# A change to a kernel

A Trainium2 kernel in raw Bass. Each change is traced through the code before it is run; then its result is given, and at the end why.

## The inputs

From the reference program:

~~~python
kernel_name = 'mk_gnn_preln_d2_gnn_r8_6cdd21'
~~~

The reference program's inputs, by name, type and shape:

~~~text
x: float32 [6250, 128]
src: int32 [206250]
dst: int32 [206250]
L0_gnn_W1: float32 [128, 128]
L0_gnn_b1: float32 [128]
L0_gnn_W2: float32 [128, 128]
L0_gnn_b2: float32 [128]
L0_gnn_ln1_g: float32 [128]
L0_gnn_ln1_b: float32 [128]
L0_gnn_ln2_g: float32 [128]
L0_gnn_ln2_b: float32 [128]
L0_gnn_ei_w1: float32 [256, 64]
L0_gnn_ei_b1: float32 [64]
L0_gnn_ei_w2: float32 [64, 64]
L0_gnn_ei_b2: float32 [64]
L0_gnn_eu_w1: float32 [320, 128]
L0_gnn_eu_b1: float32 [128]
L0_gnn_eu_w2: float32 [128, 64]
L0_gnn_eu_b2: float32 [64]
L0_gnn_lne_g: float32 [64]
L0_gnn_lne_b: float32 [64]
L0_gnn_ew_w: float32 [64, 1]
L0_gnn_ew_b: float32 [1]
L1_gnn_W: float32 [256, 128]
L1_gnn_b: float32 [128]
~~~

## The kernel

This version passes the check below. Parts that the changes do not touch are left out, as marked.

~~~python
import concourse.bass as bass
from concourse import mybir
from contextlib import ExitStack
F32 = mybir.dt.float32
I32 = mybir.dt.int32
BF16 = mybir.dt.bfloat16
F16 = mybir.dt.float16
ALU = mybir.AluOpType
ACT = mybir.ActivationFunctionType
AXX = mybir.AxisListType.X
ds = bass.ds
SP = mybir.EngineType.SP
DVE = mybir.EngineType.DVE
POOL = mybir.EngineType.Pool
def build(nc, x, src, dst, W1, b1, W2, b2, ln1_g, ln1_b, ln2_g, ln2_b, ei_w1, ei_b1, ei_w2, ei_b2,
          eu_w1, eu_b1, eu_w2, eu_b2, lne_g, lne_b, ew_w, ew_b, L1_W, L1_b, out):
    P = 128
    N, D = x.shape
    E = src.shape[0]
    NT = -(-N // P)
    NPAD = NT * P
    FULL = N // NT
    REST = N - FULL * NT
    SUB = 4
    GE = SUB * P
    U = 4
    G = -(-E // (GE * U)) * U
    STEPS = G // U
    EPAD = G * GE
    GP = STEPS
    WIN = 32
    MAXR = N // WIN + 1
    NALL = NPAD + WIN
    SW = 32
    SMAXR = N // SW + 1
    HP = P // 2
    HT = NPAD // HP
    CW = 11
    CGE = 2 * P
    CG = 26
    CB = -(-E // (CGE * CG))
    CMAXR = N // CW + 1
    CT = 25
    CELLS = NT * CW
    CN = CG * CW
    QG = G * GE // CGE
    assert SUB * SW == P and STEPS % 2 == 1 and SUB * HT <= 512
    assert CB * CG <= QG and CB % 2 == 1 and CG % 2 == 0 and CGE <= 256
    ED = ei_w2.shape[0]
    WE = ED + WIN
    PR = ED + D
    K = G * SUB
    CREDIT = 4
    LN_EPS = 1e-5
    def done(i):
        return i + 1 + CREDIT
    ctx = ExitStack()
    with ctx:
        sb = lambda n, s, d=F32: ctx.enter_context(nc.sbuf_tensor(n, s, d))
        sem = lambda n: ctx.enter_context(nc.semaphore(n))
        dram = lambda n, s, d=F32: nc.dram_tensor(n, s, d, kind="Internal").ap()
        rel_d = dram("rel_d", (EPAD,))
        span_d = dram("span_d", (G,), I32)
        base_d = dram("base_d", (G,), I32)
        deg_d = dram("deg_d", (2, NPAD))
        srcp_d = dram("srcp_d", (EPAD,), BF16)
        kept_d = dram("kept_d", (G, P, SUB * D))
        cbase_d = dram("cbase_d", (QG,), I32)
        cspan_d = dram("cspan_d", (QG,), I32)
        cell_d = dram("cell_d", (P, K))
        x_d = dram("x_d", (NPAD, D))
        tab_p = dram("tab_p", (NPAD, ED + D))
        tab_q = dram("tab_q", (NALL, ED))
        tab_pr = dram("tab_pr", (NPAD, PR + D))
        tab_qs = dram("tab_qs", (NALL, PR))
        counts_sb = sb("counts", [P, NT * CN])
        x_sb = counts_sb[:, 0:NT * D].rearrange("p (t d) -> p t d", d=D)
        h_sb = sb("h_sb", [P, NT, D])
        area = counts_sb[:, NT * D:2 * NT * D]
        counts = counts_sb[:, :].bitcast(BF16).rearrange("p (b t n) -> p b t n", b=2, t=NT)
        big = area[:, :].rearrange("p (t d) -> p t d", d=D)
        rows_first = counts_sb[:, 0:2 * U * SUB * (ED + D)].rearrange("p (s u j f) -> p s u j f", s=2, u=U, j=SUB)
        rows_again = counts_sb[:, 0:2 * U * SUB * (PR + D)].rearrange("p (s u j f) -> p s u j f", s=2, u=U, j=SUB)
        assert 2 * U * SUB * (ED + D) <= NT * D and 2 * U * SUB * (PR + D) <= 2 * NT * D and WE <= P
        rows_kept = area[:, 0:2 * U * SUB * D].rearrange("p (s u e) -> p s u e", s=2, u=U)
        o1 = 2 * U * SUB * D
        hotp = area[:, o1:o1 + 2 * GE].bitcast(BF16).rearrange("p (s e) -> p s e", s=4)
        o2 = o1 + 2 * GE
        srcp_row = area[:, o2:o2 + 2 * GE].bitcast(BF16).rearrange("p (s e) -> p s e", s=4)
        assert o2 + 2 * GE <= NT * D
        spare = 2 * NT * D
        sw_ids = counts_sb[:, spare:spare + U * SUB * SW // 2].bitcast(F16).rearrange("p (w c) -> p w c", w=SW)
        spare += U * SUB * SW // 2
        dinv_h3 = counts_sb[:, spare:spare + 3 * HT // 2].bitcast(BF16).rearrange("p (k t) -> p k t", k=3)
        spare += 3 * HT // 2
        dinv_h = counts_sb[:, spare:spare + HT]
        rest_h = counts_sb[:, spare + HT:spare + 3 * HT].rearrange("p (k t) -> p k t", k=2)
        spare += 3 * HT
        fold = counts_sb[:, spare:spare + SW]
        spare += SW
        assert spare <= NT * CN and 3 * HT % 2 == 0
        pieces = sb("pieces", [P, 3 * NT * D // 2 + 2 * 2 * (P + CELLS + 1) // 2])
        h3 = pieces[:, 0:3 * NT * D // 2].bitcast(BF16).rearrange("p (k t d) -> p k t d", k=3, d=D)
        o4 = 3 * NT * D // 2
        hit_p = pieces[:, o4:o4 + 2 * P].bitcast(BF16).rearrange("p (s j n) -> p s j n", s=2, j=2)
        o4 += 2 * P
        hit_c = pieces[:, o4:o4 + 2 * (CELLS + 1)].bitcast(BF16).rearrange("p (s j n) -> p s j n", s=2, j=2)
        dist = pieces[:, 0:GE]
        o6 = GE
        win_hit = pieces[:, o6:o6 + U * SUB * SW // 2].bitcast(BF16).rearrange("p (w c) -> p w c", w=SW)
        o6 += U * SUB * SW // 2
        rel_h = pieces[:, o6:o6 + K // 2].bitcast(F16)
        o6 += K // 2
        hotw = pieces[:, o6:o6 + 2 * U * SUB * SW].rearrange("p (s w c) -> p s w c", s=2, w=SW)
        o6 += 2 * U * SUB * SW
        parts = pieces[:, o6:o6 + 2 * U * D].rearrange("p (s f) -> p s f", s=2)
        o6 += 2 * U * D
        folded = pieces[:, o6:o6 + 2 * U * SW].rearrange("p (s w) -> p s w", s=2)
        o6 += 2 * U * SW
        junk = pieces[:, o6:o6 + U * SUB * HT].rearrange("p (j t) -> p j t", j=U * SUB)
        o6 += U * SUB * HT
        o5 = 0
        rel_rows = pieces[:, o5:o5 + 2 * U * GE].rearrange("p (s u e) -> p s u e", s=2, u=U)
        o5 += 2 * U * GE
        rel_row = rel_rows[ED:WE, :, :, :]
        srct = sb("srct", [P, K])
        iota_t = sb("iota_t", [P, HT])
        neg_p = sb("neg_p", [P, 1])
        s_off = sb("s_off", [P, 1])
        wd = sb("wd", [P, U * SUB])
        wr = sb("wr", [P, U * SUB])
        acc = sb("acc", [P, NALL])
        rel = sb("rel", [P, K])
        ew = sb("ew", [P, K])
        rawz = sb("rawz", [P, K])
        tmpb = sb("tmpb", [P, K])
        idx = sb("idx", [P, 2, U * SUB], I32)
        o_idx = 3 * NT * D // 2 - K
        idx_all = pieces[:, o_idx:o_idx + K].bitcast(I32)
        o9 = 3 * NT * D // 2
        hot = pieces[:, o9:o9 + U * SUB * WIN].rearrange("p (w c) -> p w c", w=WIN)
        o9 += U * SUB * WIN
        win = tmpb[:, 0:2 * U * PR].rearrange("p (s u f) -> p s u f", s=2, u=U)
        wu = sb("wu", [ED, D])
        wts = sb("wts", [P, U, SUB, 2])
        st16 = sb("st16", [P, U * SUB, 6])
        zw16 = sb("zw16", [P, U * SUB])
        zl16 = sb("zl16", [P, U * SUB])
        v16 = sb("v16", [P, U * SUB])
        t16 = sb("t16", [P, U * SUB])
        stage = sb("stage", [P, 2, P])
        tT = pieces[:, o5:o5 + U * GE].rearrange("p (u e) -> p u e", u=U)
        o5 += U * GE
        te = pieces[:, o9:o9 + 2 * SUB * ED].rearrange("p (s j f) -> p s j f", s=2, j=SUB)
        o9 += 2 * SUB * ED
        uT = pieces[:, o5:o5 + 2 * GE].rearrange("p (s e) -> p s e", s=2)
        o5 += 2 * GE
        assert o5 <= o_idx and o6 <= o_idx and o9 <= 3 * NT * D // 2 + 2 * P + 2 * (CELLS + 1) and 2 * U * PR <= K
        base_sb = sb("base_sb", [1, QG], I32)
        cell_ids = sb("cell_ids", [P, CELLS + 1], F16)
        part_ids = sb("part_ids", [P, P], BF16)
        staged_sums = sb("staged_sums", [P, 2, CN])
        iota_row0 = sb("iota_row0", [P, WIN])
        iota_row = sb("iota_row", [P, WIN])
        iota_i = sb("iota_i", [P, WIN], I32)
        iota_c = sb("iota_c", [P, 1], I32)
        iota_col0 = sb("iota_col0", [P, 1])
        iota_col = sb("iota_col", [P, 1])
        ident = sb("ident", [P, P])
        neg_top = sb("neg_top", [1, 1])
        rounds_sb = sb("rounds_sb", [1, 6], I32)
        s1 = sb("s1", [P, NT])
        s2 = sb("s2", [P, NT])
        dinv = sb("dinv", [P, NT])
        cinv = sb("cinv", [P, NT])
        w_pq = sb("w_pq", [P, 2 * ED])
        w1 = sb("w1", [P, D])
        w2 = sb("w2", [P, D])
        u12 = sb("u12", [P, 2 * D])
        u3 = sb("u3", [ED, D])
        l1a = sb("l1a", [P, D])
        l1b = sb("l1b", [P, D])
        rowv = sb("rowv", [P, 7, D])
        eub1 = sb("eub1", [P, 1])
        wz = sb("wz", [P, ED + 1])
        wv = sb("wv", [P, ED + 1])
        wl4 = sb("wl4", [P, SUB, ED])
        wwb = sb("wwb", [ED, P])
        pq_bias = sb("pq_bias", [P, 2 * ED])
        eiw = sb("eiw", [ED, ED])
        eib2 = sb("eib2", [ED, 2])
        eub2 = sb("eub2", [ED, 1])
        ewT = sb("ewT", [ED, P])
        ezT = sb("ezT", [ED, P])
        euwT = sb("euwT", [ED, P])
        lvec = sb("lvec", [ED, 4])
        ewb = sb("ewb", [P, 1])
        ewl = sb("ewl", [P, 1])
        zb = sb("zb", [P, 1])
        hsgw = sb("hsgw", [P, 1])
        ones = sb("ones", [ED, P])
        prod = sb("prod", [ED, 2])
        eps_ln = sb("eps_ln", [P, 1])
        pb = lambda n: ctx.enter_context(nc.psum_tensor(n, [P, 512], F32))
        pt = [pb("pt0"), pb("pt1")]
        pu = [pb("pu0"), pb("pu1")]
        pz = [pb("pz0"), pb("pz1")]
        pd = [pb("pd0"), pb("pd1")]
        s_load = sem("loaded")
        s_store = sem("stored")
        s_pool = sem("pool_step")
        s_dve = sem("dve_step")
        s_act = sem("act_step")
        s_pe = sem("pe_step")
        s_idx = sem("idx_copied")
        s_gat = [[sem(f"rows_in{s}_{u}") for u in range(U)] for s in range(2)]
        s_win = [[sem(f"window_in{s}_{u}") for u in range(U)] for s in range(2)]
        s_hotT = sem("hotT_ready")
        s_hot = sem("hot_ready")
        s_t = sem("t_done")
# ... lines 221 to 281 left out
        all_sems = [s_load, s_store, s_pool, s_dve, s_act, s_pe, s_idx, *sum(s_gat, []), *sum(s_win, []), s_hotT, s_hot, s_t,
# ... lines 283 to 288 left out
        assert sorted(s.num for s in all_sems) == list(range(all_sems[0].num, all_sems[0].num + len(all_sems)))
# ... lines 290 to 311 left out
        cells_i = pieces[:, 0:CELLS + 1].bitcast(I32)
        parts_i = pieces[:, CELLS + 1:CELLS + 1 + P].bitcast(I32)
        o7 = CELLS + 1 + P
        iota_ti = pieces[:, o7:o7 + HT].bitcast(I32)
        sw_i = pieces[:, o7 + HT:o7 + HT + U * SUB * SW].bitcast(I32)
        assert o7 + HT + U * SUB * SW <= 2 * GE + GROW
        ROUND = 1.5 * 2.0 ** 23
        gdst_i = acc[0:GP, 0:GROW].bitcast(I32)
        grel_q = acc[0:GP, 0:GROW]
        gdst = acc[0:GP, GROW:2 * GROW]
        gsrc_i = acc[0:GP, 2 * GROW:3 * GROW].bitcast(I32)
# ... lines 323 to 333 left out
        assert o8 <= o_idx
        gsrcp = tmpb[0:GP, 0:GROW // 2].bitcast(BF16)
        cell_cols = rawz
        span_row = ew[0:1, 0:G].bitcast(I32)
# ... lines 338 to 340 left out
        gint = s2[0:GP, 0:2 * U].bitcast(I32)
        cint = s2[0:GP, 8:8 + 2 * QS].bitcast(I32)
# ... lines 343 to 358 left out
        with nc.Block() as block:
            @block.gpsimd
            def _(pool):
# ... lines 362 to 370 left out
                nc.gpsimd.iota(iota_ti, pattern=[[1, HT]], base=0, channel_multiplier=0).then_inc(s_pool, 1)
# ... lines 372 to 375 left out
                nc.gpsimd.iota(sw_i, pattern=[[1, SW], [0, U * SUB]], base=0, channel_multiplier=0).then_inc(s_pool, 1)
# ... lines 377 to 420 left out
            def _(act):
# ... lines 422 to 462 left out
                for f in range(0, 4 * NF):
                    dest = (idx_all, srct, rel, cell_cols)[f // NF]
# ... lines 465 to 529 left out
            def _(dve):
# ... lines 531 to 541 left out
                nc.vector.tensor_reduce(fold, ident[:, :].rearrange("p (j w) -> p w j", w=SW), axis=AXX, op=ALU.add)
# ... lines 543 to 548 left out
                rel_link(nc.vector.tensor_reduce(gmin, v, axis=AXX, op=ALU.min))
                rel_link(nc.vector.tensor_reduce(gmax, v, axis=AXX, op=ALU.max))
# ... lines 551 to 592 left out
                src_link(nc.vector.tensor_scalar(gq, gsrc, 1.0 / HT, None, ALU.mult))
# ... lines 594 to 602 left out
                src_link(nc.vector.scalar_tensor_tensor(gt, gq, -float(HT), gsrc, ALU.mult, ALU.add))
# ... lines 604 to 606 left out
                src_link(nc.vector.scalar_tensor_tensor(gt, gneg, float(HT), gt, ALU.mult, ALU.add))
                biased(5)
                src_link(nc.vector.tensor_tensor(gsrcp, gq, gneg, ALU.subtract))
                relq_link = chain(dve, s_relq)
                relc = gdst.rearrange("p (q e) -> p q e", e=CGE)
                biased(6)
                relq_link(nc.vector.tensor_reduce(cmin, relc, axis=AXX, op=ALU.min))
                biased(7)
                relq_link(nc.vector.tensor_reduce(cmax, relc, axis=AXX, op=ALU.max))
                biased(8)
                for q in range(QS):
                    relq_link(nc.vector.tensor_scalar(grel_q[:, q * CGE:(q + 1) * CGE], relc[:, q, :], cmin[:, q:q + 1],
                                                      None, ALU.subtract))
                biased(9)
                relq_link(nc.vector.tensor_tensor(cmax, cmax, cmin, ALU.subtract))
                relq_link(nc.vector.tensor_tensor(cbase.rearrange("p (u h) -> p u h", u=U),
                                                  cmin.rearrange("p (u h) -> p u h", u=U),
                                                  gmin.unsqueeze(2).broadcast_to([GP, U, QS // U]), ALU.add))
                relq_link(nc.vector.tensor_copy(cint[:, 0:QS], cbase))
                relq_link(nc.vector.tensor_copy(cint[:, QS:2 * QS], cmax))
                biased(10)
                biased(11)
                biased(12)
                nc.vector.tensor_tensor(eib2[:, 1:2], eib2[:, 0:1], eub2[:, :], ALU.add).then_inc(s_dve, 1)
                nc.vector.tensor_tensor(lvec[:, 3:4], lvec[:, 0:1], lvec[:, 2:3], ALU.mult).then_inc(s_dve, 1)
                dve.wait_ge(s_dve, 2)
                nc.vector.tensor_copy(prod[:, 0:1], lvec[:, 3:4])
                nc.vector.tensor_scalar(wwb[:, :], ones[:, :], lvec[:, 2:3], None, ALU.mult)
                nc.vector.tensor_scalar(ewT[:, ED:P], ones[:, 0:P - ED], eib2[:, 0:1], None, ALU.mult)
                nc.vector.tensor_scalar(ezT[:, ED:P], ones[:, 0:P - ED], eib2[:, 1:2], None, ALU.mult)
                nc.vector.tensor_tensor(prod[:, 1:2], lvec[:, 1:2], lvec[:, 2:3], ALU.mult)
                dve.wait_ge(s_t, 1)
                nc.vector.tensor_copy(ewT[:, 0:ED], pd[0][0:ED, 0:ED])
                nc.vector.tensor_copy(ezT[:, 0:ED], pd[0][0:ED, 0:ED])
                nc.vector.tensor_copy(euwT[:, :], pd[0][0:ED, 256:256 + P]).then_inc(s_dve, 1)
                dve.wait_ge(s_t, 2)
                nc.vector.tensor_copy(wu[:, :], pd[1][0:ED, 0:D])
                for j in range(SUB):
                    nc.vector.tensor_copy(wl4[:, j, :], pd[1][:, 256:256 + ED])
                nc.vector.tensor_tensor(zb[:, :], ewb[:, :], pd[1][:, 141:142], ALU.add)
                nc.vector.tensor_tensor(ewl[:, :], ewb[:, :], pd[1][:, 128:129], ALU.add)
                nc.vector.tensor_copy(wz[:, :], pd[1][:, 160:160 + ED + 1])
                nc.vector.tensor_copy(wv[:, ED:ED + 1], pd[1][:, 136:137])
                nc.vector.tensor_scalar(hsgw[:, :], pd[1][:, 140:141], 0.5, None, ALU.mult)
                nc.vector.tensor_tensor(eub1[:, :], eub1[:, :], pd[1][:, 144:145], ALU.add)
                dve.wait_ge(s_load, 32)
                link = chain(dve, s_pe)
                link(nc.vector.tensor_reduce(rounds_sb[:, 0:1], span_row, axis=AXX, op=ALU.max))
                link(nc.vector.tensor_scalar(rounds_sb[:, 1:2], rounds_sb[:, 0:1], 5, None, ALU.arith_shift_right))
                link(nc.vector.tensor_scalar(rounds_sb[:, 2:3], rounds_sb[:, 1:2], 1, None, ALU.add))
                link(nc.vector.tensor_reduce(rounds_sb[:, 4:5], base_sb[:, :], axis=AXX, op=ALU.max))
                top = neg_top[0:1, 0:1]
                link(nc.vector.tensor_copy(top, rounds_sb[:, 4:5]))
                link(nc.vector.tensor_scalar(top, top, -float(CW // 2), 1.0 / CW, ALU.add, ALU.mult))
                link(nc.vector.tensor_scalar(top, top, ROUND, ROUND, ALU.add, ALU.subtract))
                link(nc.vector.tensor_scalar(top, top, 1.0, None, ALU.add))
                link(nc.vector.tensor_copy(rounds_sb[:, 3:4], top))
        end_stage()
        rounds = nc.values_load(rounds_sb[0:1, 2:3], min_val=1, max_val=MAXR)
        count_rounds = nc.values_load(rounds_sb[0:1, 3:4], min_val=1, max_val=CMAXR)
        def reset_windows(clear_weights=False, clear_rows=0):
            with nc.Block() as block:
                @block.sync
                def _(sp):
                    sp.dma_start(base_sb[:, 0:G], base_d.rearrange("(o g) -> o g", o=1)).then_inc(s_load, 16)
                    sp.wait_ge(s_load, 16)
                @block.vector
                def _(dve):
                    nc.vector.tensor_copy(iota_row[:, :], iota_row0[:, :])
                    nc.vector.tensor_copy(iota_col[:, :], iota_col0[:, :])
                    nc.vector.memset(s_off[:, :], 0.0)
                    if clear_weights:
                        nc.vector.memset(ew[:, :], 0.0)
                    if clear_rows:
                        nc.vector.memset(acc[0:clear_rows, 0:NPAD], 0.0)
            end_stage()
        def next_windows(dve, link):
            link(nc.vector.tensor_scalar(iota_row[:, :], iota_row[:, :], float(WIN), None, ALU.add))
            link(nc.vector.tensor_scalar(iota_col[:, :], iota_col[:, :], float(WIN), None, ALU.add))
            link(nc.vector.tensor_scalar(base_sb[:, 0:G], base_sb[:, 0:G], WIN, NPAD, ALU.add, ALU.min))
        def keep_rows(sp, rows, it, par, k, u, keep):
            sp.wait_ge(s_gat[par][u], 16 * SUB * (k + 1))
# ... lines 689 to 702 stand in the diff
                        pool.nop(nofuse=True)
                        pool.wait_ge(s_keep[par][u], 16 * k)
                        pool.nop(nofuse=True)
                    for j in range(SUB):
                        pool.indirect_dma_start(
                            out=rows[:, par, u, j, 0:width], out_offset=None, in_=table,
                            in_offset=bass.IndirectOffsetOnAxis(ap=idx[:, par, u * SUB + j:u * SUB + j + 1], axis=0)
                        ).then_inc(s_gat[par][u], 16)
            step(0, 0, 0, True)
            step(1, 1, 0, True)
# ... lines 713 to 719 stand in the diff
        def edge_round(update):
            width = PR if update else ED
            rows = rows_again if update else rows_first
            gtab, wtab = (tab_pr, tab_qs) if update else (tab_p, tab_q)
            used = s_u if update else s_t
            LINKS = 8
            with nc.Block() as block:
                @block.sync
                def _(sp):
                    def windows_of(it, par, k, u, firsts):
                        i = it * U + u
                        sp.dma_start(rel_row[:, par, u, :],
                                     rel_d[ds(i * GE, GE)].rearrange("(o e) -> o e", o=1)
                                     .broadcast_to([WIN, GE])).then_inc(s_win[par][u], 16)
                        sp.dma_start(win[ED:WE, par, u, 0:width], wtab[ds(firsts[u], WIN), :]
                                     ).then_inc(s_win[par][u], 16)
                    def first_windows(it, par):
                        firsts = bases_of(SP, it)
                        for u in range(U):
                            windows_of(it, par, 0, u, firsts)
                    def step(it, par, k):
                        firsts = bases_of(SP, it + 1)
                        for u in range(U):
                            keep_rows(sp, rows, it - 1, 1 - par, k - 1 + par, u, width)
                            sp.wait_ge(used, done((it - 1) * U + u))
                            windows_of(it + 1, 1 - par, k + par, u, firsts)
                    first_windows(0, 0)
                    first_windows(1, 1)
                    if not update:
                        rows_of = lambda d_: d_.rearrange("(p t) f -> p t f", t=NT)
                        sp.dma_start(rows_of(tab_pr)[:, :, 0:ED], big[:, :, 0:ED]).then_inc(s_store, 16)
                        sp.dma_start(rows_of(tab_qs[0:NPAD, :])[:, :, 0:ED], big[:, :, ED:2 * ED]).then_inc(s_store, 16)
                    with sp.Fori(0, (STEPS - 3) // 2) as q:
                        step(2 * q + 1, 1, q)
                        step(2 * q + 2, 0, q + 1)
                    step(STEPS - 2, 1, STEPS // 2 - 1)
                    for u in range(U):
                        keep_rows(sp, rows, STEPS - 2, 1, STEPS // 2 - 1, u, width)
                    for u in range(U):
                        keep_rows(sp, rows, STEPS - 1, 0, STEPS // 2, u, width)
                    if not update:
                        sp.wait_ge(s_store, 32)
                    for u in range(U):
                        sp.wait_ge(s_keep[0][u], 16 * (STEPS // 2 + 1))
                        sp.wait_ge(s_keep[1][u], 16 * (STEPS // 2))
                @block.gpsimd
                def _(pool):
                    gather_rows(pool, rows, gtab, width + D, used)
                @block.vector
                def _(dve):
                    def hotT_of(it, par, k, u):
                        i = it * U + u
                        dve.wait_ge(s_win[par][u], 32 * (k + 1))
                        dve.wait_ge(s_z, done(i - U))
                        nc.vector.tensor_scalar(
                            tT[ED:WE, u, :], rel_row[:, par, u, :],
                            iota_col[ED:WE, 0:1], None, ALU.is_equal).then_inc(s_hotT, 1)
                    def take_z(it, par, u):
                        i = it * U + u
                        if update:
                            dve.wait_ge(s_z, done(i))
                            z = pz[u % 2][:, 0:SUB * (ED + 1)].rearrange("p (j f) -> p j f", f=ED + 1)
                            for j in range(SUB):
                                nc.vector.bn_stats(st16[:, u * SUB + j, :], z[:, j, 0:ED])
                            nc.vector.tensor_copy(zw16[:, u * SUB:(u + 1) * SUB], z[:, :, ED]).then_inc(s_zcp, 1)
                        else:
                            dve.wait_ge(s_z, done(i))
                            dve.wait_ge(s_zcp, done(i - 2))
                            q = pz[u % 2][:, 0:SUB * ED].rearrange("p (j f) -> p j f", f=ED)
                            nc.vector.tensor_tensor(te[:, u % 2, :, :], rows[:, par, u, :, 0:ED], q, ALU.add
                                                    ).then_inc(s_t, 1)
                            dve.wait_ge(s_t, done(i))
                            nc.vector.scalar_tensor_tensor(te[:, u % 2, :, :].rearrange("p j f -> p (j f)"),
                                                           te[:, u % 2, :, :].rearrange("p j f -> p (j f)"), 0.0,
                                                           wl4[:, :, :].rearrange("p j f -> p (j f)"),
                                                           ALU.max, ALU.mult).then_inc(s_relu, 1)
                            dve.wait_ge(s_relu, done(i))
                            dve.wait_ge(s_sig, done(it - 1))
                            nc.vector.tensor_reduce(zl16[:, u * SUB:(u + 1) * SUB], te[:, u % 2, :, :],
                                                    axis=AXX, op=ALU.add).then_inc(s_zcp, 1)
# ... lines 800 to 819 left out
                    def hot_of(it):
                        dve.wait_ge(s_sum, done(it * U - 1))
                        nc.vector.tensor_tensor(
                            hot[:, :, :], iota_row[:, :].unsqueeze(2).broadcast_to([P, WIN, U * SUB]),
                            rel[:, ds(it * U * SUB, U * SUB)].unsqueeze(1).broadcast_to([P, WIN, U * SUB]),
                            ALU.is_equal).then_inc(s_hot, 1)
                    def keep_weights(it):
                        dve.wait_ge(s_sig, done(it))
                        nc.vector.tensor_copy(rawz[:, ds(it * U * SUB, U * SUB)],
                                              wts[:, :, :, 0].rearrange("p u j -> p (u j)")).then_inc(s_kept, 1)
                    def add(it, u, first):
                        i = it * U + u
                        a = acc[0:2, ds(first, WIN)]
# ... lines 833 to 836 left out
                    def step(it, par, k, behind, last):
                        if behind > 1:
                            keep_weights(it - 2)
                            firsts = bases_of(DVE, it - 2)
                        for u in range(U):
                            if update and not (last and u >= U - 2):
                                if u + 2 < U:
                                    hotT_of(it, par, k, u + 2)
                                else:
                                    hotT_of(it + 1, 1 - par, k + par, u + 2 - U)
                            take_z(it, par, u)
                            if behind > 1:
                                add(it - 2, u, firsts[u])
                            if behind > 0 and u == 0:
                                hot_of(it - 1)
                            if behind > 0 and update and u == 1:
                                scale(it - 1)
                        if update:
                            variance(it)
# ... lines 856 to 865 left out
                    with dve.Fori(0, (STEPS - 3) // 2) as q:
                        step(2 * q + 2, 0, q + 1, 2, False)
                        step(2 * q + 3, 1, q + 1, 2, False)
                    step(STEPS - 1, 0, STEPS // 2, 2, True)
                    if update:
                        scale(STEPS - 1)
                    for it in (STEPS - 2, STEPS - 1):
                        keep_weights(it)
                        firsts = bases_of(DVE, it)
                        for u in range(U):
                            add(it, u, firsts[u])
                            if it < STEPS - 1 and u == 0:
                                hot_of(it + 1)
                @block.tensor
                def _(pe):
                    def t_of(it, par, k, u):
                        i = it * U + u
                        pe.wait_ge(s_relu, done(i - 2))
                        pe.wait_ge(s_gat[par][u], 16 * SUB * (k + 1))
                        pe.nop(nofuse=True)
# ... lines 886 to 890 left out
                        pe.nop(nofuse=True)
# ... lines 892 to 928 left out
                    def q_of(it, par, k, u):
# ... lines 930 to 932 left out
                        pe.wait_ge(s_gat[par][u], 16 * SUB * (k + 1))
                        pe.nop(nofuse=True)
# ... lines 935 to 938 left out
                    def step(it, par, k, first, last):
                        for u in range(U):
                            if not update:
                                q_of(it, par, k, u)
                            elif u < U - 1:
                                t_of(it, par, k, u + 1)
                                z_of(it, u)
                                u_of(it, par, u + 1)
                            elif not last:
                                t_of(it + 1, 1 - par, k + par, 0)
                                z_of(it, u)
                                u_of(it + 1, 1 - par, 0)
                            else:
                                z_of(it, u)
                        if not first:
                            for u in range(U):
                                degree_of(it - 1, u)
# ... lines 956 to 961 left out
                    with pe.Fori(0, (STEPS - 3) // 2) as q:
                        step(2 * q + 1, 1, q, False, False)
                        step(2 * q + 2, 0, q + 1, False, False)
                    step(STEPS - 2, 1, STEPS // 2 - 1, False, False)
                    step(STEPS - 1, 0, STEPS // 2, False, True)
                    for u in range(U):
                        degree_of(STEPS - 1, u)
                @block.scalar
                def _(act):
# ... lines 971 to 1005 left out
                    def step(it, par, k, first, last=False):
                        for u in range(U):
                            if not update and u + 2 < U:
                                hotT_by_distance(it, par, k, u + 2)
                            elif not update and not last:
                                hotT_by_distance(it + 1, 1 - par, k + par, u + 2 - U)
                            if update:
                                relus(it, u)
                            if update and u == 0 and not first:
                                root_of(it - 1)
                            if u == 2 and not first:
                                weights_of(it - 1)
# ... lines 1018 to 1022 left out
                    with act.Fori(0, (STEPS - 3) // 2) as q:
                        step(2 * q + 1, 1, q, False)
                        step(2 * q + 2, 0, q + 1, False)
                    step(STEPS - 2, 1, STEPS // 2 - 1, False)
                    step(STEPS - 1, 0, STEPS // 2, False, True)
                    if update:
                        root_of(STEPS - 1)
                    weights_of(STEPS - 1)
# ... lines 1031 to 1042 left out
        def sum_kept_round(x_again=False):
# ... lines 1044 to 1052 left out
            def two_by_two(eng, step):
                step(0, 0, 0, 0, STEPS)
                with eng.Fori(0, (STEPS - 3) // 2) as q:
                    step(2 * q + 1, 1, q, 1, STEPS)
                    step(2 * q + 2, 0, q + 1, 1, STEPS)
                step(STEPS - 2, 1, (STEPS - 3) // 2, 1, 2)
                step(STEPS - 1, 0, (STEPS - 1) // 2, 1, 1)
            with nc.Block() as block:
                @block.sync
                def _(sp):
                    def load(it, par):
                        for q in range(PAIRS):
                            sp.wait_ge(s_sq, done(it * PAIRS + q - 2 * PAIRS))
                            for h in range(2):
                                sp.dma_start(srcp_row[h * HP:(h + 1) * HP, par * PAIRS + q, :],
                                             srcp_d[ds((it * U + 2 * q + h) * GE, GE)].rearrange("(o e) -> o e", o=1)
                                             .broadcast_to([HP, GE])).then_inc(s_win[par][q], 16)
                        for u in range(U):
                            i = it * U + u
                            sp.wait_ge(s_sum, sums_to(i - 2 * U))
                            sp.dma_start(rows_kept[:, par, u, :], kept_d[ds(i, 1), :, :].rearrange("o p f -> (o p) f")
                                         ).then_inc(s_gat[par][u], 16)
                    def step(it, par, k, before, left):
                        if left > 1:
                            load(it + 1, 1 - par)
# ... lines 1078 to 1085 left out
                def _(act):
# ... lines 1087 to 1105 left out
                    def stage_folded(it, par):
                        act.wait_ge(s_fold, done(it))
                        act.wait_ge(s_acc, done((it - 2) * U + U - 1 + U))
                        nc.scalar.activation(folded[:, par, :], fold_bank[par][:, 0:U * SW], ACT.Copy).then_inc(s_staged, 1)
                    def step(it, par, k, before, left):
                        if before:
                            stage_parts(it - 1, 1 - par)
                        if left > 2:
                            one_hots(it + 2, par, k + 1)
                        if before:
                            stage_folded(it - 1, 1 - par)
# ... lines 1117 to 1119 left out
                    stage_parts(STEPS - 1, 0)
                    stage_folded(STEPS - 1, 0)
                @block.tensor
                def _(pe):
# ... lines 1124 to 1126 left out
                    def look(it, par):
                        for q in range(PAIRS):
# ... lines 1129 to 1132 left out
                            for j in range(SUB):
                                for k in range(3):
                                    for h in range(2):
                                        mm = nc.tensor.matmul(looked[2 * q + h][:, j * HT:(j + 1) * HT],
# ... lines 1137 to 1141 left out
                    def sums(it, par, k):
                        pe.wait_ge(s_hot, done(it))
                        pe.wait_ge(s_stage, done(it - 2))
                        for u in range(U):
                            pe.wait_ge(s_gat[par][u], 16 * (k + 1))
                            for j in range(SUB):
                                nc.tensor.matmul(parts_bank[par][j * SW:(j + 1) * SW, u * D:(u + 1) * D],
# ... lines 1149 to 1151 left out
                    def fold_windows(it, par):
                        pe.wait_ge(s_stage, done(it))
                        pe.wait_ge(s_staged, done(it - 2))
                        for u in range(U):
                            mm = nc.tensor.matmul(fold_bank[par][:, u * SW:(u + 1) * SW], parts[:, par, u * D:(u + 1) * D],
                                                  fold, start=True, stop=True)
                        mm.then_inc(s_fold, 1)
                    def step(it, par, k, before, left):
                        if left > 1:
                            look(it + 1, 1 - par)
                        sums(it, par, k)
                        if before:
                            fold_windows(it - 1, 1 - par)
                    look(0, 0)
                    two_by_two(pe, step)
                    fold_windows(STEPS - 1, 0)
                @block.vector
                def _(dve):
# ... lines 1170 to 1172 left out
                    link(nc.vector.tensor_scalar(rel_h, rel[:, :], s_off[:, 0:1], 2.0 * SW, ALU.subtract, ALU.min))
                    def window_hits(it):
                        dve.wait_ge(s_hot, done(it - 1))
                        nc.vector.tensor_tensor(win_hit, sw_ids,
                                                rel_h[:, ds(it * NS, NS)].unsqueeze(1).broadcast_to([P, SW, NS]),
                                                ALU.is_equal).then_inc(s_hit, 1)
                    def pick(it, u):
# ... lines 1180 to 1182 left out
                        for j in range(SUB):
                            last = nc.vector.scalar_tensor_tensor(
                                junk[:, u * SUB + j, :], iota_t[:, :], srct[:, ds(i * SUB + j, 1)],
                                looked[u][:, j * HT:(j + 1) * HT], ALU.is_equal, ALU.mult,
                                accum_out=wd[:, u * SUB + j:u * SUB + j + 1])
                        last.then_inc(s_pick, 1)
                    def weigh(it):
                        dve.wait_ge(s_pick, done(it * U + U - 1))
                        nc.vector.tensor_tensor(wr[:, :], wd[:, :], ew[:, ds(it * NS, NS)], ALU.mult).then_inc(s_w, 1)
                    def hot_of(it, par):
# ... lines 1193 to 1195 left out
                        nc.vector.tensor_tensor(hotw[:, par, :, :], win_hit,
                                                wr[:, :].unsqueeze(1).broadcast_to([P, SW, NS]),
                                                ALU.mult).then_inc(s_hot, 1)
                    def step(it, par, k, before, left):
                        window_hits(it)
                        for u in range(U):
                            pick(it, u)
                        weigh(it)
                        hot_of(it, par)
                    two_by_two(dve, step)
                @block.gpsimd
                def _(pool):
# ... lines 1208 to 1210 left out
                    def step(it, par, k, before, left):
                        pool.wait_ge(s_staged, done(it))
                        firsts = bases_of(POOL, it)
                        for u in range(U):
                            i = it * U + u
                            a = acc[:, ds(firsts[u], SW)]
                            pool.wait_ge(s_acc, done(i - 1 + U))
                            nc.gpsimd.tensor_tensor(a, a, folded[:, par, u * SW:(u + 1) * SW],
                                                    ALU.add).then_inc(s_acc, 1)
                    two_by_two(pool, step)
            end_stage()
            with nc.Block() as block:
                @block.vector
                def _(dve):
                    nc.vector.tensor_scalar(s_off[:, :], s_off[:, :], float(SW), None, ALU.add)
                    nc.vector.tensor_scalar(base_sb[:, 0:G], base_sb[:, 0:G], SW, NPAD, ALU.add, ALU.min)
            end_stage()
        def count_round():
# ... lines 1229 to 1231 left out
            with nc.Block() as block:
                @block.vector
                def _(dve):
# ... lines 1235 to 1241 left out
                    with dve.Fori(0, CB) as b:
                        for g in range(CG):
                            i = b * CG + g
                            dve.wait_ge(s_built, done(i - 2))
                            for j in range(2):
                                nc.vector.tensor_scalar(hit_p[:, g % 2, j, :], part_ids[:, :],
                                                        ew[:, ds(i * 2 + j, 1)], None, ALU.is_equal)
                                last = nc.vector.tensor_scalar(hit_c[:, g % 2, j, :], cell_ids[:, :],
                                                               code[:, ds(i * 2 + j, 1)], None, ALU.is_equal)
                            last.then_inc(s_hit, 1)
                @block.tensor
                def _(pe):
# ... lines 1254 to 1281 left out
                    with pe.Fori(1, CB // 2) as q:
# ... lines 1283 to 1287 left out
                def _(act):
# ... lines 1289 to 1310 left out
                    with act.Fori(1, CB // 2) as q:
# ... lines 1312 to 1316 left out
                def _(pool):
                    pool.sem_inc(s_acc, CREDIT + CG)
                    def batch(b, par):
                        pool.wait_ge(s_staged, done(b))
                        for g0 in range(0, CG, U):
                            n = min(U, CG - g0)
                            firsts = nc.values_load_multi_w_load_instructions(
                                base_sb[0:1, ds(b * CG + g0, n)], engines=(POOL,), min_val=0, max_val=NPAD)[1]
                            for g in range(g0, g0 + n):
                                a = acc[:, ds(firsts[g - g0], CW)]
# ... lines 1327 to 1329 left out
                    with pool.Fori(0, CB // 2) as q:
# ... lines 1331 to 1540 left out
        def finish_second():
            staged_, turned_, rest_, lanes, (mean_, gap_, var_, rstd_, shift_, *_) = room(area)
            code = tmpb
            with nc.Block() as block:
# ... lines 1545 to 1594 left out
                def _(dve):
# ... lines 1596 to 1616 left out
                    nc.vector.tensor_tensor(ew[:, :], idx_all, srct[:, :], ALU.subtract).then_inc(s_upper, 1)
# ... lines 1618 to 1717 left out
        def finish_last():
            staged_ = room(pieces)[0]
            norms, scales_ = s1, s2
            with nc.Block() as block:
# ... lines 1722 to 1730 left out
                def _(dve):
# ... lines 1732 to 1739 left out
                    def sum_squares(c):
                        a, n = CHUNKS[c]
                        dve.wait_ge(s_sq, c + 1)
                        nc.vector.tensor_reduce(norms[:, a:a + n], h_sb[:, a:a + n, :], axis=AXX, op=ALU.add).then_inc(s_stats, 1)
# ... lines 1744 to 1801 left out
        def transpose_project(source, weight=None, width=D, into=None, add=False, to_acc=False):
# ... lines 1803 to 1806 left out
            assert FULLS % 2 == 0 and FULLS > 2 and width <= P
            def slots(row, n):
                return row[:, 0:n * P].rearrange("p (t f) -> p t f", f=P)
            with nc.Block() as block:
                @block.tensor
                def _(pe):
# ... lines 1813 to 1832 left out
                    with pe.Fori(0, FULLS // 2 - 1) as q:
# ... lines 1834 to 1845 left out
                def _(dve):
                    dve.sem_inc(s_dve, CREDIT)
                    def one(b, par, n):
                        dve.wait_ge(s_pe, done(b))
                        if to_acc:
                            nc.vector.tensor_copy(
                                acc[:, 0:NPAD].rearrange("f (p t) -> f t p", t=NT)[:, ds(b * TB, n), :],
# ... lines 1853 to 1856 left out
                    with dve.Fori(0, FULLS // 2) as q:
# ... lines 1858 to 1862 left out
                def _(act):
# ... lines 1864 to 1866 left out
                    def fetch(b, par, n):
                        act.wait_ge(s_pe, done(b - 2))
                        act.nop(nofuse=True)
                        nc.scalar.activation(slots(staged[:, par, :], n), source[:, ds(b * TB, n), :],
                                             ACT.Copy).then_inc(s_stage, 1)
                    def take(b, par, n):
                        if not to_acc:
                            act.wait_ge(s_u, done(b))
                            act.nop(nofuse=True)
                            nc.scalar.activation(into[:, ds(b * TB, n), 0:width],
# ... lines 1877 to 1879 left out
                    with act.Fori(0, FULLS // 2 - 1) as q:
# ... lines 1881 to 1891 left out
        def degrees():
            with nc.Block() as block:
                @block.sync
                def _(sp):
# ... lines 1896 to 1899 left out
                    for h in range(2):
                        sp.dma_start(dinv_h[h * HP:(h + 1) * HP, :],
                                     deg_d[0, :].rearrange("(p t) -> p t", t=HT)).then_inc(s_load, 16)
# ... lines 1903 to 1924 left out
        def aggregate(x_again=False):
# ... lines 1926 to 1928 left out
            with nc.Fori(0, rounds):
                sum_kept_round(x_again)
        reset_windows(clear_weights=True, clear_rows=2)
        with nc.Fori(0, rounds):
# ... lines 1933 to 1936 left out
        with nc.Fori(0, rounds):
# ... lines 1938 to 1940 left out
        with nc.Fori(0, count_rounds):
# ... lines 1942 to 1962 left out
~~~

## The check

Each version is built for the chip and then run in the instruction-level simulator with its race detector on. The run must end, and the outputs must be finite and agree with the reference within bounds. A version can fail by a data race, a semaphore race, a deadlock, NaN or inf, wrong values, a read of memory that it has not written, or a refusal by the build. The simulator fills memory that was never written with NaN and refuses most reads of bytes that still belong to an earlier tile. The race detector takes semaphore waits and drains, with what follows from them, as order. Queue order serves between TensorE's matmuls and transposes, except in the row-tile case below; on another engine it does not order a compute instruction's write after an earlier compute instruction's read, whatever the distance. It also counts as data races, when nothing orders them, two engines on one PSUM bank and 32-partition quadrant, reads included; two matmuls from different row tiles of one tiling mode into one bank and quadrant; and two Pool instructions in which different Q7 cores both read or both write the same 16 partitions, the cores being counted from each operand's start partition. A wait on an engine's compute instruction covers its earlier compute instructions. Most reads of SBUF or PSUM bytes last written under another tensor's name are refused, padding included.

## Change 1, to the kernel above

~~~diff
--- before.py
+++ after.py
@@ -689,14 +689,13 @@
             sp.dma_start(kept_d[ds(it * U + u, 1), :, :].rearrange("o p (j d) -> (o p) j d", d=D),
                          rows[:, par, u, :, keep:keep + D]).then_inc(s_keep[par][u], 16)
         def gather_rows(pool, rows, table, width, free):
-            def step(it, par, k, first):
-                if not first:
-                    for u in range(U):
-                        pool.wait_ge(s_gat[par][u], 16 * SUB * k)
+            def step(it, par, k, first, pairs=2):
+                if par == 0:
+                    n = pairs * U * SUB
+                    nc.gpsimd.tensor_copy(idx[:, 0:pairs, :].rearrange("p s c -> p (s c)"),
+                                          idx_all[:, ds(it * U * SUB, n)]).then_inc(s_idx, 1)
+                    pool.wait_ge(s_idx, k + 1)
                     pool.nop(nofuse=True)
-                nc.gpsimd.tensor_copy(idx[:, par, :], idx_all[:, ds(it * U * SUB, U * SUB)]).then_inc(s_idx, 1)
-                pool.wait_ge(s_idx, it + 1)
-                pool.nop(nofuse=True)
                 for u in range(U):
                     if not first:
                         pool.wait_ge(free, done((it - 2) * U + u))
@@ -713,7 +712,7 @@
             with pool.Fori(0, (STEPS - 3) // 2) as q:
                 step(2 * q + 2, 0, q + 1, False)
                 step(2 * q + 3, 1, q + 1, False)
-            step(STEPS - 1, 0, STEPS // 2, False)
+            step(STEPS - 1, 0, STEPS // 2, False, 1)
         def bases_of(eng, it):
             return nc.values_load_multi_w_load_instructions(
                 base_sb[0:1, ds(it * U, U)], engines=(eng,), min_val=0, max_val=NALL - WIN)[1]
~~~

### Trace

1. The diff, in order.
 - Hunk 1, signature: `step` in `gather_rows` gains `pairs=2`.
 - Hunk 1, removal: for a non-first step, four waits `pool.wait_ge(s_gat[par][u], 16 * SUB * k)` go, together with their nop. They stood in front of the index copy.
 - Hunk 1, copy: one `tensor_copy` per step into `idx[:, par, :]` (16 columns) becomes one per `par == 0` step into `idx[:, 0:pairs, :]` (32 columns, both slots). It reads `idx_all[:, ds(it * U * SUB, n)]`.
 - Hunk 1, semaphore: the wait on `s_idx` goes from `it + 1` to `k + 1`, and only on even steps.
 - Hunk 2: the last step passes `pairs=1`.

2. Shapes and operands. `idx` is `[P, 2, U * SUB]` I32, that is 128 × 2 × 16. `idx[:, 0:2, :].rearrange("p s c -> p (s c)")` is contiguous, 32 columns. The source `idx_all` is a bitcast I32 slice of K columns, K = G·SUB = STEPS·16. Both sides are I32 in SBUF with 128 partitions, and the engine is Pool, which may use SBUF. With `pairs=1` both sides are 16 columns. The operands are legal, and no new memory is asked for.

3. Bounds of the source. STEPS is odd by the assert.
 - it = 0 copies columns 0 to 31, which serve it = 0 and it = 1.
 - it = 2 copies 32 to 63.
 - The last loop trip is q = (STEPS-3)/2 - 1, so its even step is it = STEPS-3 and its copy serves STEPS-3 and STEPS-2.
 - The tail is it = STEPS-1 with n = 16, ending at column STEPS·16 = K.
 Nothing runs past the end, and every iteration gets its own indices: slot 0 for even, slot 1 for odd.

4. Count of `s_idx`. Is `k + 1` right?
 - it = 0 has k = 0: one increment, wait for 1.
 - it = 2 has k = q+1 = 1: second increment, wait for 2.
 - it = STEPS-1 has k = STEPS//2 and is the copy numbered STEPS//2 + 1, and the wait is for that value.
 The former wait of `it + 1` shows a start from zero without credit. Each wait is met by copies Pool has already issued, so no hang follows from it. The printed lines show no other waiter on `s_idx`; the left-out ones are not judged.

5. Do odd steps read written indices? Step 1 does no copy and reads `idx[:, 1, ...]`. Those bytes were written by the copy of step 0, and Pool already passed `pool.wait_ge(s_idx, k + 1)` in step 0, before any later gather. The read after write closes there.

6. Who still reads `idx` when the next copy writes it? The readers are the indirect DMAs: `in_offset=bass.IndirectOffsetOnAxis(ap=idx[:, par, u * SUB + j:u * SUB + j + 1], axis=0)`, 16 per step, each raising `s_gat[par][u]` by 16 on completion. In the removed code, the copy for it = 2 first waited for `s_gat[0][u] >= 64` on all four u, so the gathers of it = 0, the last readers of slot 0, had finished. Slot 1 had the same guard at it = 3.

7. The first trips after the change, on the Pool queue.
 - it = 0: copy into slots 0 and 1, wait `s_idx >= 1`, 16 gathers from slot 0.
 - it = 1, first: no `free` or keep wait, 16 gathers from slot 1.
 - it = 2 (par 0, k = 1, not first): the first instruction is the copy into `idx[:, 0:2, :]`.
 Between the last gather of it = 1 and that copy stands no wait at all. Between the gathers of it = 0 and that copy there is none either, since it = 1 has `first` True. So the copy overwrites slot 0 while it = 0 may be in flight, and slot 1 right behind the 16 gathers of it = 1.

8. Does a remaining wait cover it from elsewhere? The `free` wait `done((it - 2) * U + u)` and the keep wait `s_keep[par][u] >= 16 * k` come after the copy inside the same step, so they order the gathers that follow and not the copy. For a middle trip it = 2m, the preceding waits are those of it = 2m-1: `free` up to 4(2m-3)+u and `s_keep[1][u]` at 16(m-1), which cover iterations up to 2m-3. Iterations 2m-2 (slot 0) and 2m-1 (slot 1) are both uncovered. The wait on `s_idx` also stands after the copy and counts only copies, not the gathers.

9. Could queue order serve? The Trainium skill's page on DMA says the ordering an author has is the completion semaphore, and that a transfer issued from GpSimd is built by Q7 cores and moved by separate engines. The skill's GPSIMD page adds that consecutive Pool instructions are no barrier between the cores: each core goes on to the next instruction as it finishes its own share. The copy is spread over all eight cores by partition, while descriptors are generated by a pair. So the offset read, whether charged to the DMA or to the Pool instruction, precedes the copy only in issue order. By the check's text semaphore waits and drains, with what follows from them, count as order, and queue order serves between TensorE's matmuls and transposes; on another engine it does not order even a compute instruction's write after an earlier compute instruction's read, whatever the distance. The write after read in `idx` is therefore unordered.

10. What else did the removed waits protect? Row slots: the gathers of it = 2 write `rows[:, 0, u, ...]`, whose readers are the keep store and the compute engines. `s_keep[0][u] >= 16` follows `keep_rows`, which waits for `s_gat[0][u] >= 64`, and `free` covers the compute side. `s_gat` itself therefore cannot be raised for the next round before the earlier 64 has arrived. Rows and `s_gat` counts stay ordered.

11. Cores: the copy reads and writes from partition 0 on both operands, so each core stays on its own 16 partitions. Nothing new arises there.

12. Weighing. Counts, bounds, the read side and row reuse all hold. The fault is in `idx`: the copy at it = 2, and at every later even step, overwrites index columns of gathers whose completion Pool has not waited for. It stands on every schedule, at the first non-first even step of the first gathering round. Stale or mixed rows could follow as wrong values, but the unordered access is met first. The forecast is a data race on `idx`.

Verdict before the run: it fails with a data race (chance of passing: 6 in 100).

### Result

The version failed with a data race.

~~~text
RaceCondition: Single-core race (core 0)
WRITE(idx) without proper synchronization with prior op READ(idx) that updates rows_in0_0 to 16, but this WRITE only waited on rows_in0_0 >= 0.
Prior Instruction I-1446 :  PL DMACopy out=[dt.float32@counts_set:[[14014, 128], [1, 192]]] in=[dt.float32@tab_p_set:[[192, 6272], [1, 192]], dt.int32@idx_set:[[32, 128], [1, 1]], R[Pool_last_index_1444]] queue=qPoolDynamic mode=Copy oob_is_err=True cce_op=AluOpType.bypass single_packet=False ant_dge_precooked=False  update:S[rows_in0_0]+=16
Current Instruction I-1545 :  PL TensorCopy out=[dt.int32@idx_set:[[32, 128], [1, 32]]] in=[dt.int32@pieces_set:R[Pool_tmp_1558][[10744, 128], [1, 32]]]  update:S[idx_copied]++1
~~~

## Trying a fix

Steps 7 and 8 found this. I-1545 is the 32-column copy at it = 2; I-1446 is a slot-0 gather raising `rows_in0_0`, that is `s_gat[0][0]`, to 16, against a wait of only 0. Each copied slot needs its completed gathers, `16 * SUB * k`, beforehand.

~~~diff
--- before.py
+++ after.py
@@ -692,4 +692,9 @@
             def step(it, par, k, first, pairs=2):
                 if par == 0:
+                    if not first:
+                        for s in range(pairs):
+                            for u in range(U):
+                                pool.wait_ge(s_gat[s][u], 16 * SUB * k)
+                            pool.nop(nofuse=True)
                     n = pairs * U * SUB
                     nc.gpsimd.tensor_copy(idx[:, 0:pairs, :].rearrange("p s c -> p (s c)"),
~~~

At it = 2m, k is m, and each slot has been gathered m times, so both counts are exactly `16 * SUB * k`. The last step overwrites slot 0 only and waits for it only. All awaited gathers are already issued, so no deadlock should follow, and later increments come after the waits. Row reuse keeps its `free` and `s_keep` waits. The remaining risk is a left-out user of `idx` or `s_idx`, which seems small. Chance of passing: 93 in 100.

The patched version passed the check.

The run confirms that waiting for both slots' gathers clears the race without a deadlock; it was not run on a chip. The patch cures the fault and keeps the merged copy. It gives up an overlap: except at the last step, which waits for slot 0 only, gathers of it = 2m (m at least 1) are now issued only after those of it = 2m-1 complete, where the first kernel waited at that point for those of it = 2m-2. No other printed place needs the same mend.

## Why change 1 failed

The check's rule decides: semaphore waits and drains, with what follows from them, count as order, and issue order on Pool does not put a compute instruction's write after the index read of an earlier indirect DMA. Before the change, each copy except the first into each slot waited on the four semaphores of its own slot before it rewrote that slot.

Whether a chip would be harmed is open (not run). The Trainium skill's GPSIMD page says consecutive Pool instructions are no barrier between Q7 cores, so issue order alone does not protect the offset read.

The trace in hindsight. The forecast was right. Steps 7 and 8 decided it, and both hold. Step 4 inferred the zero start of `s_idx` from the old `it + 1`; its reset between rounds is not printed.

The message settles step 9's open point about who is charged with the offset read: the DMACopy. It reports a gather that reads slot 0; the overwrite of slot 1, which follows from step 7, is not reported. The patched version waits for both slots, so no run tested either wait alone.

To carry over. When per-slot index copies are merged into one copy over several slots, check that a completion wait for the gathers still reading every covered slot, or an explicit plain drain on Pool, stands before the copy; waits placed before the next gathers come too late.
